# Attention step loop: a PSUM copy of the softmax weights for the message product, with the selector transposes reordered on the TensorEngine

A Trainium2 kernel in raw Bass, reviewed for correctness before it was run.

## The reference

~~~python
import numpy as np
import jax
import jax.numpy as jnp
def _softmax(x, axis=-1):
    return jax.nn.softmax(x, axis=axis)
def _gelu(x):
    return jax.nn.gelu(x, approximate=True)
def _silu(x):
    return jax.nn.silu(x)
def _sigmoid(x):
    return jax.nn.sigmoid(x)
def _layernorm(x, axis=-1, eps=1e-05):
    m = jnp.mean(x, axis=axis, keepdims=True)
    v = jnp.var(x, axis=axis, keepdims=True)
    return (x - m) / jnp.sqrt(v + eps)
def _scatter_add(tgt, idx, src, axis=0):
    return tgt.at[idx].add(src)
def _segment_sum(src, seg, n):
    return jax.ops.segment_sum(src, seg, n)
kernel_name = 'mk_gnn_preln_d2_gnn_r8_ce20ba'
def setup_inputs(seed: int=0):
    np.random.seed(seed)
    _w = jnp.asarray
    def _rec_inputs():
        import jax
        import jax.numpy as jnp
        _gk = jax.random.key(seed)
        x = -0.0003713 + 1 * jax.random.normal(jax.random.fold_in(_gk, 1), (6250, 128), jnp.float32)
        src = jax.random.randint(jax.random.fold_in(_gk, 2), (100000,), 0, 6250, jnp.int32)
        dst = jnp.minimum((6250 * jax.random.uniform(jax.random.fold_in(_gk, 3), (100000,)) ** 2.0).astype(jnp.int32), 49999)
        _o = jnp.argsort(dst, stable=True)
        src = src[_o]
        dst = dst[_o]
        edge_attr_128 = 5.93493e-05 + 1.00006 * jax.random.normal(jax.random.fold_in(_gk, 11), (100000, 128), jnp.float32)
        return (x, src, dst, edge_attr_128)
    x, src, dst, edge_attr_128 = _rec_inputs()
    def _L0_gnn_setup():
        import jax, jax.numpy as jnp
        import numpy as np
        N_NODES = 12500
        N_EDGES = 75000
        D_NODE = 128
        D_EDGE = 128
        HIDDEN = 128
        LN_EPS = 1e-05
        key = jax.random.key(seed)
        ks = jax.random.split(key, 12)
        x = jax.random.normal(ks[0], (N_NODES, D_NODE), dtype=jnp.float32)
        edge_index = jax.random.randint(ks[1], (2, N_EDGES), 0, N_NODES, dtype=jnp.int64)
        edge_attr = jax.random.normal(ks[2], (N_EDGES, D_EDGE), dtype=jnp.float32)
        in_dim = D_NODE + D_EDGE
        s1 = 1.0 / np.sqrt(in_dim)
        s2 = 1.0 / np.sqrt(HIDDEN)
        W1 = jax.random.uniform(ks[3], (in_dim, HIDDEN), minval=-s1, maxval=s1, dtype=jnp.float32)
        b1 = jax.random.uniform(ks[4], (HIDDEN,), minval=-s1, maxval=s1, dtype=jnp.float32)
        W2 = jax.random.uniform(ks[5], (HIDDEN, HIDDEN), minval=-s2, maxval=s2, dtype=jnp.float32)
        b2 = jax.random.uniform(ks[6], (HIDDEN,), minval=-s2, maxval=s2, dtype=jnp.float32)
        W3 = jax.random.uniform(ks[7], (HIDDEN, D_NODE), minval=-s2, maxval=s2, dtype=jnp.float32)
        b3 = jax.random.uniform(ks[8], (D_NODE,), minval=-s2, maxval=s2, dtype=jnp.float32)
        ln_w = jnp.ones((D_NODE,), dtype=jnp.float32)
        ln_b = jnp.zeros((D_NODE,), dtype=jnp.float32)
        return {'x': x, 'edge_index': edge_index, 'edge_attr': edge_attr, 'W1': W1, 'b1': b1, 'W2': W2, 'b2': b2, 'W3': W3, 'b3': b3, 'ln_w': ln_w, 'ln_b': ln_b}
    _L0_gnn_all = _L0_gnn_setup()
    _L0_gnn_in = {k: v for k, v in _L0_gnn_all.items() if k in ('W1', 'b1', 'W2', 'b2', 'W3', 'b3', 'ln_w', 'ln_b')}
    del _L0_gnn_all
    def _L1_gnn_setup():
        import jax, jax.numpy as jnp
        import numpy as np
        N, E, D, H, L, FF = (6250, 62500, 128, 8, 2, 512)
        HD = D // H
        def _layernorm(x, g, b):
            mu = jnp.mean(x, axis=-1, keepdims=True)
            var = jnp.mean(jnp.square(x - mu), axis=-1, keepdims=True)
            return (x - mu) * jax.lax.rsqrt(var + 1e-05) * g + b
        def _forward(edge_index, x, Wq, bq, Wk, bk, Wv, bv, Wo, bo, Wpos, bpos, Wdeg, bdeg, ln1_g, ln1_b, ln2_g, ln2_b, W1, b1, W2, b2):
            n = x.shape[0]
            loops = jnp.arange(n, dtype=edge_index.dtype)
            src = jnp.concatenate([edge_index[0], loops])
            dst = jnp.concatenate([edge_index[1], loops])
            scale = np.float32(np.sqrt(HD))
            for l in range(L):
                xn = _layernorm(x, ln1_g[l], ln1_b[l])
                deg = jax.ops.segment_sum(jnp.ones_like(src, dtype=x.dtype), src, num_segments=n)
                deg = (deg - deg.mean()) / (jnp.std(deg, ddof=1) + 1e-06)
                pos = xn @ Wpos[l] + bpos[l] + deg[:, None] * Wdeg[l][0] + bdeg[l]
                xp = xn + pos
                q = (xp @ Wq[l] + bq[l]).reshape(n, H, HD)
                k = (xp @ Wk[l] + bk[l]).reshape(n, H, HD)
                v = (xp @ Wv[l] + bv[l]).reshape(n, H, HD)
                att = jnp.einsum('ehd,ehd->eh', q[dst], k[src]) / scale
                att = jnp.nan_to_num(jnp.clip(att, -50.0, 50.0), nan=0.0, posinf=50.0, neginf=-50.0)
                m = jax.ops.segment_max(att, dst, num_segments=n)
                ex = jnp.exp(att - m[dst])
                s = jax.ops.segment_sum(ex, dst, num_segments=n)
                alpha = ex / (s[dst] + 1e-16)
                msg = (v[src] * alpha[:, :, None]).reshape(-1, D)
                aggr = jax.ops.segment_sum(msg, dst, num_segments=n)
                x = x + (aggr @ Wo[l] + bo[l])
                h = jax.nn.gelu(_layernorm(x, ln2_g[l], ln2_b[l]) @ W1[l] + b1[l], approximate=False)
                x = x + (h @ W2[l] + b2[l])
            return x
        key = jax.random.key(seed)
        ks = jax.random.split(key, 16)
        inp = {'x': jax.random.normal(ks[0], (N, D), jnp.float32), 'edge_index': jax.random.randint(ks[1], (2, E), 0, N, jnp.int32)}
        def w(k, shape, fan_in):
            return jax.random.normal(k, shape, jnp.float32) / np.float32(np.sqrt(fan_in))
        inp['Wq'] = w(ks[2], (L, D, D), D)
        inp['Wk'] = w(ks[3], (L, D, D), D)
        inp['Wv'] = w(ks[4], (L, D, D), D)
        inp['Wo'] = w(ks[5], (L, D, D), D)
        inp['Wpos'] = w(ks[6], (L, D, D), D)
        inp['Wdeg'] = w(ks[7], (L, 1, D), 1)
        inp['W1'] = w(ks[8], (L, D, FF), D)
        inp['W2'] = w(ks[9], (L, FF, D), FF)
        for name, shape in [('bq', (L, D)), ('bk', (L, D)), ('bv', (L, D)), ('bo', (L, D)), ('bpos', (L, D)), ('bdeg', (L, D)), ('ln1_b', (L, D)), ('ln2_b', (L, D)), ('b1', (L, FF)), ('b2', (L, D))]:
            inp[name] = jnp.zeros(shape, jnp.float32)
        inp['ln1_g'] = jnp.ones((L, D), jnp.float32)
        inp['ln2_g'] = jnp.ones((L, D), jnp.float32)
        return inp
    _L1_gnn_all = _L1_gnn_setup()
    _L1_gnn_in = {k: v for k, v in _L1_gnn_all.items() if k in ('Wq', 'bq', 'Wk', 'bk', 'Wv', 'bv', 'Wo', 'bo', 'Wpos', 'bpos', 'Wdeg', 'bdeg', 'ln1_g', 'ln1_b', 'ln2_g', 'ln2_b', 'W1', 'b1', 'W2', 'b2')}
    del _L1_gnn_all
    return {'x': x, 'src': src, 'dst': dst, 'edge_attr_128': edge_attr_128, 'L0_gnn_W1': _L0_gnn_in['W1'], 'L0_gnn_b1': _L0_gnn_in['b1'], 'L0_gnn_W2': _L0_gnn_in['W2'], 'L0_gnn_b2': _L0_gnn_in['b2'], 'L0_gnn_W3': _L0_gnn_in['W3'], 'L0_gnn_b3': _L0_gnn_in['b3'], 'L0_gnn_ln_w': _L0_gnn_in['ln_w'], 'L0_gnn_ln_b': _L0_gnn_in['ln_b'], 'L1_gnn_Wq': _L1_gnn_in['Wq'], 'L1_gnn_bq': _L1_gnn_in['bq'], 'L1_gnn_Wk': _L1_gnn_in['Wk'], 'L1_gnn_bk': _L1_gnn_in['bk'], 'L1_gnn_Wv': _L1_gnn_in['Wv'], 'L1_gnn_bv': _L1_gnn_in['bv'], 'L1_gnn_Wo': _L1_gnn_in['Wo'], 'L1_gnn_bo': _L1_gnn_in['bo'], 'L1_gnn_Wpos': _L1_gnn_in['Wpos'], 'L1_gnn_bpos': _L1_gnn_in['bpos'], 'L1_gnn_Wdeg': _L1_gnn_in['Wdeg'], 'L1_gnn_bdeg': _L1_gnn_in['bdeg'], 'L1_gnn_ln1_g': _L1_gnn_in['ln1_g'], 'L1_gnn_ln1_b': _L1_gnn_in['ln1_b'], 'L1_gnn_ln2_g': _L1_gnn_in['ln2_g'], 'L1_gnn_ln2_b': _L1_gnn_in['ln2_b'], 'L1_gnn_W1': _L1_gnn_in['W1'], 'L1_gnn_b1': _L1_gnn_in['b1'], 'L1_gnn_W2': _L1_gnn_in['W2'], 'L1_gnn_b2': _L1_gnn_in['b2']}
def reference(x, src, dst, edge_attr_128, L0_gnn_W1, L0_gnn_b1, L0_gnn_W2, L0_gnn_b2, L0_gnn_W3, L0_gnn_b3, L0_gnn_ln_w, L0_gnn_ln_b, L1_gnn_Wq, L1_gnn_bq, L1_gnn_Wk, L1_gnn_bk, L1_gnn_Wv, L1_gnn_bv, L1_gnn_Wo, L1_gnn_bo, L1_gnn_Wpos, L1_gnn_bpos, L1_gnn_Wdeg, L1_gnn_bdeg, L1_gnn_ln1_g, L1_gnn_ln1_b, L1_gnn_ln2_g, L1_gnn_ln2_b, L1_gnn_W1, L1_gnn_b1, L1_gnn_W2, L1_gnn_b2):
    import jax
    import jax.numpy as jnp
    def _L0_gnn_ref(x, edge_index, edge_attr, W1, b1, W2, b2, W3, b3, ln_w, ln_b):
        import jax, jax.numpy as jnp
        import numpy as np
        N_NODES = 12500
        N_EDGES = 75000
        D_NODE = 128
        D_EDGE = 128
        HIDDEN = 128
        LN_EPS = 1e-05
        col = edge_index[1]
        agg = jax.ops.segment_sum(edge_attr, col, num_segments=x.shape[0])
        h = jnp.concatenate([x, agg], axis=-1)
        h = jax.nn.relu(h @ W1 + b1)
        h = jax.nn.relu(h @ W2 + b2)
        h = h @ W3 + b3
        mu = jnp.mean(h, axis=-1, keepdims=True)
        var = jnp.mean(jnp.square(h - mu), axis=-1, keepdims=True)
        h = (h - mu) * jax.lax.rsqrt(var + LN_EPS) * ln_w + ln_b
        return h
    def _L1_gnn_ref(x, edge_index, Wq, bq, Wk, bk, Wv, bv, Wo, bo, Wpos, bpos, Wdeg, bdeg, ln1_g, ln1_b, ln2_g, ln2_b, W1, b1, W2, b2):
        import jax, jax.numpy as jnp
        import numpy as np
        N, E, D, H, L, FF = (6250, 62500, 128, 8, 2, 512)
        HD = D // H
        def _layernorm(x, g, b):
            mu = jnp.mean(x, axis=-1, keepdims=True)
            var = jnp.mean(jnp.square(x - mu), axis=-1, keepdims=True)
            return (x - mu) * jax.lax.rsqrt(var + 1e-05) * g + b
        def _forward(edge_index, x, Wq, bq, Wk, bk, Wv, bv, Wo, bo, Wpos, bpos, Wdeg, bdeg, ln1_g, ln1_b, ln2_g, ln2_b, W1, b1, W2, b2):
            n = x.shape[0]
            loops = jnp.arange(n, dtype=edge_index.dtype)
            src = jnp.concatenate([edge_index[0], loops])
            dst = jnp.concatenate([edge_index[1], loops])
            scale = np.float32(np.sqrt(HD))
            for l in range(L):
                xn = _layernorm(x, ln1_g[l], ln1_b[l])
                deg = jax.ops.segment_sum(jnp.ones_like(src, dtype=x.dtype), src, num_segments=n)
                deg = (deg - deg.mean()) / (jnp.std(deg, ddof=1) + 1e-06)
                pos = xn @ Wpos[l] + bpos[l] + deg[:, None] * Wdeg[l][0] + bdeg[l]
                xp = xn + pos
                q = (xp @ Wq[l] + bq[l]).reshape(n, H, HD)
                k = (xp @ Wk[l] + bk[l]).reshape(n, H, HD)
                v = (xp @ Wv[l] + bv[l]).reshape(n, H, HD)
                att = jnp.einsum('ehd,ehd->eh', q[dst], k[src]) / scale
                att = jnp.nan_to_num(jnp.clip(att, -50.0, 50.0), nan=0.0, posinf=50.0, neginf=-50.0)
                m = jax.ops.segment_max(att, dst, num_segments=n)
                ex = jnp.exp(att - m[dst])
                s = jax.ops.segment_sum(ex, dst, num_segments=n)
                alpha = ex / (s[dst] + 1e-16)
                msg = (v[src] * alpha[:, :, None]).reshape(-1, D)
                aggr = jax.ops.segment_sum(msg, dst, num_segments=n)
                x = x + (aggr @ Wo[l] + bo[l])
                h = jax.nn.gelu(_layernorm(x, ln2_g[l], ln2_b[l]) @ W1[l] + b1[l], approximate=False)
                x = x + (h @ W2[l] + b2[l])
            return x
        return _forward(edge_index, x, Wq, bq, Wk, bk, Wv, bv, Wo, bo, Wpos, bpos, Wdeg, bdeg, ln1_g, ln1_b, ln2_g, ln2_b, W1, b1, W2, b2)
    edge_index = jnp.stack([src, dst])
    h = jnp.maximum(_layernorm(x, axis=-1), 0.0)
    x = x + _L0_gnn_ref(h, edge_index, edge_attr_128, L0_gnn_W1, L0_gnn_b1, L0_gnn_W2, L0_gnn_b2, L0_gnn_W3, L0_gnn_b3, L0_gnn_ln_w, L0_gnn_ln_b)
    h = jnp.maximum(_layernorm(x, axis=-1), 0.0)
    x = x + _L1_gnn_ref(h, edge_index, L1_gnn_Wq, L1_gnn_bq, L1_gnn_Wk, L1_gnn_bk, L1_gnn_Wv, L1_gnn_bv, L1_gnn_Wo, L1_gnn_bo, L1_gnn_Wpos, L1_gnn_bpos, L1_gnn_Wdeg, L1_gnn_bdeg, L1_gnn_ln1_g, L1_gnn_ln1_b, L1_gnn_ln2_g, L1_gnn_ln2_b, L1_gnn_W1, L1_gnn_b1, L1_gnn_W2, L1_gnn_b2)
    return x
_drawn_inputs = setup_inputs
def setup_inputs(seed=0):
    import zlib
    import numpy as np
    out = dict(_drawn_inputs(seed))
    spreads = {'L0_gnn_ln_w': (1.0, 0.2),
     'L0_gnn_ln_b': (0.0, 0.1),
     'L1_gnn_bq': (0.0, 0.1),
     'L1_gnn_bk': (0.0, 0.1),
     'L1_gnn_bv': (0.0, 0.1),
     'L1_gnn_bo': (0.0, 0.1),
     'L1_gnn_bpos': (0.0, 0.1),
     'L1_gnn_bdeg': (0.0, 0.1),
     'L1_gnn_ln1_g': (1.0, 0.2),
     'L1_gnn_ln1_b': (0.0, 0.1),
     'L1_gnn_ln2_g': (1.0, 0.2),
     'L1_gnn_ln2_b': (0.0, 0.1),
     'L1_gnn_b1': (0.0, 0.1),
     'L1_gnn_b2': (0.0, 0.1)}
    factors = {}
    for name, (base, spread) in spreads.items():
        noise = np.random.default_rng([zlib.crc32(name.encode()), seed]).standard_normal(out[name].shape)
        drawn = base * np.exp(spread * noise) if base else spread * noise
        out[name] = jnp.asarray(drawn.astype(out[name].dtype))
    for name, factor in factors.items():
        out[name] = (out[name] * factor).astype(out[name].dtype)
    return out
~~~

## The kernel before

This version passed the check below.

Parts that the change does not touch are left out, as marked.

~~~python
from contextlib import ExitStack
import concourse.bass as bass
from concourse import mybir
ALU = mybir.AluOpType
ACT = mybir.ActivationFunctionType
AX_X = mybir.AxisListType.X
F32 = mybir.dt.float32
BF16 = mybir.dt.bfloat16
I32 = mybir.dt.int32
ENGINE = mybir.EngineType
P = 128
N, E, D = 6250, 100000, 128
HEADS, HD, LAYERS, FF = 8, 16, 2, 512
MW = D + HEADS
EPS = 1e-5
CLIP = 50.0
SUM_GUARD = 1e-16 * 1.9287498e-22
NT = -(-N // P)
NPAD = NT * P
LAST_ROWS = N - (NT - 1) * P
CLAMPED = "the step tables are clamped to this range where they are built"
SHIFT = 7
RSQRT_SEED = float(0x5F3759DF)
NEWTON = 3
AT_EDGES = 128
AT_TILES = -(-E // AT_EDGES)
QUAD, QUADS = 4, 16
BODY = QUAD * QUADS
AT_MOST = AT_TILES + NT - 1
AT_BODIES = -(-AT_MOST // BODY)
AT_STEPS = AT_BODIES * BODY
AT_QUADS = AT_BODIES * QUADS
KV_SLOTS = 32
KV_QUADS = KV_SLOTS // QUAD
HALVES = BODY // KV_SLOTS
SEL_SLOTS = 8
SELT_SLOTS = 4
GROUP = 4
ES_SUB = 4
ES_EDGES = P * ES_SUB
ES_TILES = -(-E // ES_EDGES)
ES_SLOTS = 4
ES_BODIES = -(-(ES_TILES + NT - 1) // (2 * ES_SLOTS))
ES_ROUNDS = 2 * ES_BODIES
ES_STEPS = ES_ROUNDS * ES_SLOTS
ES_DONE = ES_STEPS - ES_SLOTS
assert ES_DONE >= ES_TILES + NT - 1
POOL_ODD = 0
DVE_SLOTS = ((0, 1), (1,))
DVE_BODY = 3
ACT_SLOTS = 2
ACT_FIRST = ES_SLOTS - ACT_SLOTS
HIST_ROWS = 125
HIST_COLS = E // HIST_ROWS
HIST_ROUND = -(-HIST_COLS // ES_ROUNDS)
HIST_PAD = HIST_ROUND * ES_ROUNDS
UNIT, BUFS = 4, 4
UNITS = -(-NT // UNIT)
UPS = FF // P
X_SLOTS = 6
X_LOAD, X_STATS, X_SCALE = 14, 16, 17
assert X_SCALE + UNITS <= ES_BODIES - 1
UNIT_WORDS = 5 * UNIT * D + UNIT * FF
assert UNIT * P <= 512 and NT == (UNITS - 1) * UNIT + 1
DUO = 2
DUOS = -(-NT // DUO)
FULL = DUOS - 1
assert NT == FULL * DUO + 1
SPAN = QUADS // 2
ARENA = (2 * KV_SLOTS * D + (SEL_SLOTS * QUAD + QUAD + SELT_SLOTS * QUAD) * P + 2 * QUAD * D + 2 * QUAD * (MW + 3 * HEADS)
         + UNIT * (4 * D + 2 * P + FF + 3 * D))
LAG = 3
UPDATE_SLOT = 1
TWICE = 2
HALF = SPAN * QUAD
ALONE = HALF - TWICE
HALF_SHIFT = HALF.bit_length() - 1
assert HALF == KV_SLOTS == 1 << HALF_SHIFT and HALVES == 2 and FULL % TWICE == 0
SHARE_HALVES = FULL
MOST_ALONE = AT_TILES
MOST_FULL = AT_TILES - 1
# ... lines 82 to 98 left out
def gnn_kernel(nc, A, out):
    x, src, dst, edge_attr = A["x"], A["src"], A["dst"], A["edge_attr_128"]
    ES = Table(0, "es", ES_EDGES, ES_TILES, ES_STEPS, False)
    AT = Table(1, "at", AT_EDGES, AT_TILES, AT_STEPS, True)
    TABLES = (ES, AT)
    ctx = ExitStack()
    with ctx:
        ctx.enter_context(nc.allow_non_contiguous_dma(reason="columns of indices and of small parameters"))
        def sb(name, shape, dt=F32):
            return ctx.enter_context(nc.sbuf_tensor(name, shape, dt))
        def sem(name):
            return ctx.enter_context(nc.semaphore(name))
        def sems(name, n):
            return [sem(f"{name}{i}") for i in range(n)]
        def dram(name, shape, dt=F32):
            return nc.dram_tensor(name, shape, dt).ap()
# ... lines 115 to 121 left out
        q_all = sb("queries", [P, NT, D])
        agg = sb("aggregate", [P, NT, MW])
        iota_n = sb("iota_n", [P, P])
        ident = sb("ident", [P, P])
# ... lines 126 to 151 left out
        norm_stat = [sb(f"norm_stat{b}", [P, 6, UNIT]) for b in range(BUFS)]
        att_s = [sb(f"att_self{b}", [P, 6, UNIT * HEADS]) for b in range(BUFS)]
        arena = sb("arena", [P, ARENA])
        bank = ctx.enter_context(nc.psum_tensor("bank", [P, 8, 512], F32))
# ... lines 156 to 163 left out
        FAMILIES = 4
# ... lines 165 to 235 left out
        prod = area.take(2 * QUAD * D).rearrange("p (k j d) -> p k j d", k=2, j=QUAD)
        msg = area.take(2 * QUAD * MW).rearrange("p (k j c) -> p k j c", k=2, j=QUAD)
        att = area.take(2 * 3 * QUAD * HEADS).rearrange("p (k i c) -> p k i c", k=2, i=3)
        upd = []
        attention_words = area.used[0]
# ... lines 241 to 325 left out
        LOAD_PARTS = 10
        WL_LOADS = LAYERS * (3 + 1 + 1 + 1 + 1 + 3 + 7 + 1 + 2)
# ... lines 328 to 439 left out
        def dve_prepare(dve):
# ... lines 441 to 454 left out
            dve.tensor_copy(tile_iota, iota_i[:, 0:P])
            link(dve, dve.tensor_copy(hist_iota, iota_i[:, 0:P].unsqueeze(2).to_broadcast([P, P, HIST_ROUND])))
            dve_steps(dve, ES)
            dve_done(dve, ES, 0, ES.chunks)
# ... lines 459 to 473 left out
        START_BANK, TILE_BANK = 4, 5
# ... lines 475 to 515 left out
        AHEAD_BANK = 2
        FAR, SHARED, SECOND = 2000.0, 4000.0, 4100.0
        NULL_STEP = float(AT.steps - 1)
# ... lines 519 to 541 left out
        def dve_count_steps(dve):
# ... lines 543 to 549 left out
            dve.tensor_tensor(second, AT.step_id, AT.off, ALU.is_gt)
            link(dve, dve.tensor_tensor(lower, AT.ftile.unsqueeze(1).to_broadcast([P, n, k]),
                                        iota_n[:, 1:NT].unsqueeze(2).to_broadcast([P, n, k]), ALU.is_lt))
            link(dve, dve.tensor_tensor(second, second, AT.ftile, ALU.mult))
            dve.tensor_reduce(counts[:, 0:n], lower, AX_X, ALU.add)
            link(dve, dve.tensor_tensor(same, second.unsqueeze(1).to_broadcast([P, FULL, k]),
                                        odd_tiles.to_broadcast([P, FULL, k]), ALU.is_equal))
            dve.tensor_reduce(counts[:, n:n + FULL], same, AX_X, ALU.add).then_inc(s_pairs, 1)
        def pe_count_steps(pe):
            pe.wait_ge(s_pairs, 2)
            pe.matmul(bank[:, AHEAD_BANK, 0:NT - 1 + FULL], ones_f[:, :], counts[:, :], start=True, stop=True).then_inc(s_ahead, 1)
        def dve_order_steps(dve, part):
# ... lines 562 to 565 left out
            def rows(a, n=DUOS):
                return a.unsqueeze(1).to_broadcast([P, n, a.shape[1]])
            def columns(a, n=DUOS):
                return a.unsqueeze(2).to_broadcast([P, a.shape[1], n])
            less, share = (g_[:, 0:DUOS * DUOS].rearrange("p (u v) -> p u v", u=DUOS) for g_ in grid)
            if part == 0:
# ... lines 572 to 624 left out
        QS = 1.0 / float(HD) ** 0.5
        W_BANK, REL_BANK, SRC_BANK, DEG_BANK = 1, 3, 1, 7
        SUM_AT = (0, 64)
        REL_CHUNKS = (range(0, 4), range(4, AT.step_chunks))
        def dve_weights(dve, n):
            if n == 0:
                dve.wait_ge(s_wl, 16 * WL_LOADS)
                for l in range(LAYERS):
# ... lines 633 to 635 left out
                    for i, k in enumerate((1, 2, 4)):
                        last = dve.tensor_copy(bc_l[l][:, i, :], c[:, k:k + 1].to_broadcast([P, P]))
                    last.then_inc(s_wprep, 1)
            if n == 1:
# ... lines 640 to 699 left out
        def pe_steps(pe, T):
            pe.wait_ge(s_steps, T.no + 1)
            last = pe.matmul(small(T, 0), tri, T.ones_steps[:, :, 1], start=True, stop=T.chunks == 1, skip_group_check=True)
            for c in range(T.chunks - 1):
                last = pe.matmul(small(T, 0)[:, c + 1:], ones_b, T.ones_steps[:, c:c + 1, 1].to_broadcast([P, T.chunks - 1 - c]),
                                 start=False, stop=c == T.chunks - 2, skip_group_check=True)
            last.then_inc(s_incl, 1)
# ... lines 707 to 823 left out
        STOPS = tuple(range(2, 29))
# ... lines 825 to 924 left out
        def dve_edge_sums(dve):
# ... lines 926 to 928 left out
            def low_one_hots(m, h):
                return dve.tensor_tensor(oh_lo[h], hist_iota[0:HIST_ROWS, :, :],
                                         codes_of(src_lo, m).unsqueeze(1).to_broadcast([HIST_ROWS, P, HIST_ROUND]), ALU.is_equal)
            def high_one_hots(m, h):
                return dve.tensor_tensor(oh_hi[h], tile_iota[0:HIST_ROWS, 0:NT].unsqueeze(1).to_broadcast([HIST_ROWS, HIST_ROUND, NT]),
                                         codes_of(src_hi, m).unsqueeze(2).to_broadcast([HIST_ROWS, HIST_ROUND, NT]), ALU.is_equal)
            def select(m, h, s):
                if not (isinstance(m, int) and m < 2):
                    dve.wait_ge(es_summed, (m - 2) * ES_SLOTS + s + 1)
                dve.tensor_tensor(es_sel[:, h, s, :, :], iota_n[:, :].unsqueeze(1).to_broadcast([P, ES_SUB, P]),
                                  es_dst[:, bass.ds(m * ES_SLOTS + s, 1), :].rearrange("p s j -> p (s j)").unsqueeze(2)
                                  .to_broadcast([P, ES_SUB, P]), ALU.is_equal).then_inc(es_sel_dve, 1)
            def body(i, first, last):
                _, tiles = nc.values_load_multi_w_load_instructions(
# ... lines 943 to 1021 left out
        SELF = ("prod", "logit", "number", "clip", "att", "self")
# ... lines 1023 to 1029 left out
        TRANSFERS = {"loaded": 1, "saved": 1, "kept": 1, "out": 2}
# ... lines 1031 to 1106 left out
        def pool_dense(pool):
# ... lines 1108 to 1113 left out
            def add_row(u, o, a, row):
                pool.tensor_tensor(o[u.b][:, 0:u.t, :], a[u.b][:, 0:u.t, :], row.to_broadcast([P, u.t, D]), ALU.add
                                   ).then_inc(unit_sem("pool", u), 1)
            def mlp_step(a, c, d, e):
# ... lines 1118 to 1129 left out
                if c:
                    pool.wait_ge(*done("act", "z1", c))
                    pool.tensor_tensor(z[c.b][:, 0:c.t, :], z[c.b][:, 0:c.t, :], rows_0[:, 1:2, :].to_broadcast([P, c.t, D]), ALU.mult
                                       ).then_inc(unit_sem("pool", c), 1)
            return mlp_step
# ... lines 1135 to 1183 left out
        def act_dense(act):
# ... lines 1185 to 1196 left out
            def exp(u):
                act.wait_ge(*done("dve", "att", u))
                act.activation(u.nodes(agg, D, MW), att_s[u.b][:, 2, 0:u.t * HEADS].rearrange("p (t h) -> p t h", h=HEADS),
                               ACT.Exp).then_inc(unit_sem("act", u), 1)
            def free(u):
                if u.again:
# ... lines 1203 to 1230 left out
        def dve_dense(dve):
# ... lines 1232 to 1256 left out
            def loop_logits(u):
                rows, n = qkv[u.b][:, 0:u.t, :], u.t * HEADS
                raw, number, logit = (att_s[u.b][:, i, 0:n] for i in range(3))
                dve.wait_ge(*done("dve", f"qkv{u.t - 1}", u))
                count(u, dve.tensor_tensor(z[u.b][:, 0:u.t, :], rows[:, :, 0:D], rows[:, :, D:2 * D], ALU.mult))
                dve.wait_ge(*done("dve", "prod", u))
                count(u, dve.tensor_reduce(raw, z[u.b][:, 0:u.t, :].rearrange("p t (h c) -> p (t h) c", h=HEADS), AX_X, ALU.add))
                dve.wait_ge(*done("dve", "logit", u))
                count(u, dve.tensor_tensor(number, raw, raw, ALU.is_equal))
# ... lines 1266 to 1268 left out
            def loop_messages(u):
                rows = qkv[u.b][:, 0:u.t, :]
                dve.wait_ge(*done("act", "exp", u))
                count(u, dve.tensor_tensor(u.nodes(agg).rearrange("p t (h c) -> p t h c", h=HEADS),
                                           rows[:, :, 2 * D:3 * D].rearrange("p t (h c) -> p t h c", h=HEADS),
                                           u.nodes(agg, D, MW).unsqueeze(3).to_broadcast([P, u.t, HEADS, HD]), ALU.mult))
            def mlp_step(a, c, d, e):
                if d:
                    dve.wait_ge(*done("pool", "x1", d))
                    stats(d, 2, xo)
                if c:
                    dve.wait_ge(*done("pe", "o", c))
                    count(c, dve.tensor_tensor(xob[c.b][:, 0:c.t, :], from_bank(c), rows_0[:, 0:1, :].to_broadcast([P, c.t, D]), ALU.add))
                    dve.wait_ge(*done("dve", "o", c))
                    stats(c, 1, xob)
# ... lines 1284 to 1302 left out
        SLOT = {"sums": UPDATE_SLOT, "x1": 2,
# ... lines 1304 to 1308 left out
        GAPS, PE_GAPS = 9, 2
        GAP = {"guard": (SLOT["sums"], 8), "inverse": (SLOT["sums"] + 1, 0), "an": (SLOT["sums"] + 1, 1),
               "stats0": (SLOT["x"] + 1, 8), "stats1": (SLOT["y"] + 1, 4),
               "qkv0": (14, 0), "qkv1": (14, 1), "prod": (14, 2), "logit": (14, 3), "clip": (14, 4), "att": (14, 5),
               "weights": (15, 0), "self": (15, 1)}
        STAT_HOPS = 5 + 3 * NEWTON
        BEHIND = {5: 9, 6: 10, 7: 11, 8: 12, 9: 13, 12: 14, 13: 15}
        assert sorted(BEHIND.values()) == list(range(SPAN + 1, 2 * SPAN))
        UPDATE_TRANSFERS = {"x1": (0, 1), "kept": (1, 1), "out": (2, 0)}
        UPDATE_UNITS, UPDATE_TILES, UPDATE_BANKS = (FULL - 1, 1, 1), (DUO, DUO, 1), ((6, 7), (0, 1), (2, 3))
        WHO, SETS, PARTS = ("pe", "act", "dve"), range(3), range(2)
        update_sem = {(who, part, b): sem(f"{who}_{('update', 'project')[part]}{b}") for who in WHO for part in PARTS for b in SETS}
        update_move = {(name, b): sem(f"update_{name}{b}") for name in UPDATE_TRANSFERS for b in SETS}
        class Updated:
# ... lines 1323 to 1342 left out
            def atts(self, i):
                return att_s[self.b][:, i, 0:self.t * HEADS]
            def stats(self, k):
                b = BUFS - 1 if k == 1 and self.b == 0 else self.b
# ... lines 1347 to 1434 left out
        def pe_update(pe, l):
# ... lines 1436 to 1439 left out
            def node_product(u, weights, acts, row, *plus):
                o = u.bank(1)
                pe.matmul(o, ones_f[0:1, :], row.unsqueeze(1).to_broadcast([1, u.t, D]), start=True, stop=True)
                for a in plus:
                    pe.matmul(o, ident[:, :], a, start=False, stop=True, skip_group_check=True)
# ... lines 1445 to 1492 left out
        def act_update(act, l):
# ... lines 1494 to 1507 left out
            def stages(r, u):
# ... lines 1509 to 1527 left out
                if u.more:
# ... lines 1529 to 1533 left out
                    if r == SLOT["exp"]:
                        act.wait_ge(*u.done("dve", "att"))
                        act.activation(u.atts(5), u.atts(2), ACT.Exp).then_inc(u.sem("act", 1), 1)
            return stages
        def dve_update(dve, l):
            def count(u, ins, part=1):
                ins.then_inc(u.sem("dve", part), 1)
            def heads(a):
                return a.rearrange("p t (h c) -> p t h c", h=HEADS)
            def per_head(a, u):
                return a.rearrange("p (t h) -> p t h", h=HEADS).unsqueeze(3).to_broadcast([P, u.t, HEADS, HD])
            def stats(u, k, rows, hop):
                mean_var, (var_eps, root, part, shift), halves = u.stats(k)
# ... lines 1547 to 1560 left out
                    dve.wait_ge(*u.done("dve", f"var{k}"))
                    count(u, dve.tensor_scalar(root.bitcast(I32), var_eps.bitcast(I32), -0.5, RSQRT_SEED, ALU.mult, ALU.add), k)
                for n in range(NEWTON):
                    if hop == 4 + 3 * n:
                        dve.wait_ge(*u.done("dve", f"root{k}_{n - 1}" if n else f"seed{k}"))
                        count(u, dve.scalar_tensor_tensor(out=part, in0=root, scalar=-0.5, in1=root, op0=ALU.mult, op1=ALU.mult), k)
                    if hop == 5 + 3 * n:
                        dve.wait_ge(*u.done("dve", f"square{k}_{n}"))
                        count(u, dve.tensor_tensor(part, part, var_eps, ALU.mult), k)
                    if hop == 6 + 3 * n:
                        dve.wait_ge(*u.done("dve", f"ratio{k}_{n}"))
                        count(u, dve.scalar_tensor_tensor(out=root, in0=part, scalar=1.5, in1=root, op0=ALU.add, op1=ALU.mult), k)
                if hop == 4 + 3 * NEWTON:
                    dve.wait_ge(*u.done("dve", f"root{k}_{NEWTON - 1}"))
                    count(u, dve.scalar_tensor_tensor(out=shift, in0=mean_var[:, :, 0], scalar=-1.0, in1=root, op0=ALU.mult, op1=ALU.mult), k)
            def project(u, t):
                if t == 0 and u.again:
                    dve.wait_ge(*u.moved("out", 1))
                    dve.sem_inc(Z.turn, 1)
                dve.wait_ge(*u.done("pe", f"qkv{t}"))
                count(u, dve.scalar_tensor_tensor(out=u["qkv"][:, t, :], in0=wdeg_bc[l + 1][:, :], scalar=u.degree()[:, t:t + 1],
                                                  in1=bank[:, UPDATE_BANKS[u.b][(t + 1) % 2], 0:3 * D], op0=ALU.mult, op1=ALU.add))
            def loop(u, at):
                rows = u["qkv"]
                raw, number, logit = (u.atts(i) for i in range(3))
                for t in range(u.t):
                    if at == GAP[f"qkv{t + DUO - u.t}"]:
                        project(u, t)
                if at == GAP["prod"]:
                    dve.wait_ge(*u.done("dve", f"qkv{u.t - 1}"))
                    count(u, dve.tensor_tensor(u["zn"], rows[:, :, 0:D], rows[:, :, D:2 * D], ALU.mult))
                if at == GAP["logit"]:
                    dve.wait_ge(*u.done("dve", "prod"))
                    count(u, dve.tensor_reduce(raw, u["zn"].rearrange("p t (h c) -> p (t h) c", h=HEADS), AX_X, ALU.add))
                if at == GAP["clip"]:
                    dve.wait_ge(*u.done("dve", "logit"))
                    count(u, dve.tensor_tensor(number, raw, raw, ALU.is_equal))
                    count(u, dve.tensor_scalar(logit, raw, -CLIP, CLIP, ALU.max, ALU.min))
                if at == GAP["att"]:
                    dve.wait_ge(*u.done("dve", "clip"))
                    count(u, dve.tensor_tensor(logit, logit, number, ALU.mult))
                if at == GAP["weights"]:
                    dve.wait_ge(*u.done("act", "exp"))
                    count(u, dve.tensor_copy(u.nodes(agg, D, MW), u.atts(5).rearrange("p (t h) -> p t h", h=HEADS)))
                if at == GAP["self"]:
                    dve.wait_ge(*u.done("act", "exp"))
                    count(u, dve.tensor_tensor(heads(u.nodes(agg)), heads(u["qkv"][:, :, 2 * D:3 * D]), per_head(u.atts(5), u), ALU.mult))
            def weighted(u, at):
                if at == GAP["guard"]:
                    count(u, dve.tensor_scalar(u.atts(3).rearrange("p (t h) -> p t h", h=HEADS), u.nodes(agg, D, MW), SUM_GUARD, None, ALU.add), 0)
                if at == GAP["inverse"]:
                    dve.wait_ge(*u.done("dve", "guard"))
                    count(u, dve.reciprocal(u.atts(4), u.atts(3)), 0)
                if at == GAP["an"]:
                    if u.again:
                        dve.wait_ge(*u_before(u).done("pe", "up0"))
                        dve.sem_inc(Z.turn, 1)
                    dve.wait_ge(*u.done("dve", "inverse"))
                    count(u, dve.tensor_tensor(heads(u["z"]), heads(u.nodes(agg)), per_head(u.atts(4), u), ALU.mult), 0)
            def stages(r, u, gap):
                at = (r, gap)
                if u.more:
                    loop(u, at)
                weighted(u, at)
                for k, rows, ready in ((0, "x", "x"), (1, "y", "y")):
                    hop = (r - GAP[f"stats{k}"][0]) * GAPS + gap - GAP[f"stats{k}"][1]
                    if 0 <= hop < STAT_HOPS and (k == 0 or u.more):
                        if hop == 0:
                            dve.wait_ge(*u.done("act", ready))
                        stats(u, k, u[rows], hop)
            return stages
        class Attention:
            def __init__(self):
                self.kv_in = sems("kv_loaded", KV_QUADS)
                self.idx = sem("idx_staged")
                self.turn = sem("gather_turn")
                self.sel = sem("sel_ready")
                self.dist = sem("dist_ready")
                self.selt = sem("selt_ready")
                self.selt_sb = sem("selt_copied")
                self.qe = sem("q_spread")
                self.prod = sem("prod_ready")
                self.att = sem("att_chain")
                self.logit = sem("logits_ready")
                self.ex = sem("exp_ready")
                self.msg = sem("msg_ready")
                self.sum = sem("summed")
                self.added = sem("added")
        Z = Attention()
        ATT_BANK = ((0, 1), (2, 3), 4)
        def sums_of(j):
            return bank[:, ATT_BANK[2] + j // 2, j % 2 * 256:j % 2 * 256 + MW]
        def run_bodies(eng, body):
            for i in range(LAG + 1):
                body(i, i == 0, False)
            with eng.Fori(LAG + 1, AT_BODIES - 1) as i:
                body(i, False, False)
            body(AT_BODIES - 1, False, True)
        def gathers(r):
            return QUAD - TWICE if r == QUADS - 1 else QUAD
        def gathered(bodies, r):
            per_body = [sum(gathers(q) for q in range(r % KV_QUADS, n, KV_QUADS)) for n in (r + 1, QUADS)]
            return 16 * (per_body[0] + bodies * per_body[1])
        def pool_attention(pool, l):
            k0 = l * AT_QUADS
            def body(i, first, last):
                for r in range(QUADS):
                    slot = r % (KV_QUADS)
                    k = i * QUADS + r
                    if not (first and r < KV_QUADS):
                        pool.wait_ge(Z.msg, k0 + k - KV_QUADS + 1)
                    half = r * QUAD // KV_SLOTS
                    if slot == 0:
                        pool.wait_ge(Z.idx, (k0 // QUADS + i) * HALVES + half + 1)
                    pool.sem_inc(Z.turn, 1)
                    for j in range(gathers(r)):
                        n = slot * QUAD + j
                        pool.indirect_dma_start(kv[:, n, :], None, kv_dram[l], bass.IndirectOffsetOnAxis(idx_stage[:, half % 2, n:n + 1], 0)
                                                ).then_inc(Z.kv_in[slot], 16)
            run_bodies(pool, body)
        def sp_attention(sp, l):
            update = Updates(sp, l, sp_update(sp, l))
            def body(i, first, last):
                for r in range(QUADS):
                    update(i, r)
            run_bodies(sp, body)
            update.rest()
        def act_attention(act, l):
            k0 = l * AT_QUADS
            update = Updates(act, l, act_update(act, l))
            def select(k, r, step, first):
                if not first:
                    act.wait_ge(Z.sel, (k0 + k))
                for j in range(QUAD):
                    m = act.activation(dist[:, j, :], iota_n[:, :], ACT.Abs, bias=at_negdst[:, bass.ds(step + j, 1)])
                m.then_inc(Z.dist, 1)
                act.wait_ge(Z.dist, k0 + k + 1)
                if not (isinstance(k, int) and k < SEL_SLOTS):
                    act.wait_ge(Z.sum, (k0 + k - SEL_SLOTS + 1) * QUAD)
                act.activation(sel[:, r % SEL_SLOTS, :, :], dist, ACT.Relu, scale=-1.0, bias=1.0).then_inc(Z.sel, 1)
            def copy_t(k, r):
                act.wait_ge(Z.selt, k0 + k + 1)
                if not (isinstance(k, int) and k < SELT_SLOTS):
                    act.wait_ge(Z.qe, k0 + k - SELT_SLOTS + 1)
                act.activation(sel_t[:, r % SELT_SLOTS, :, :], bank[:, ATT_BANK[0][r % 2], :].rearrange("p (j e) -> p j e", j=QUAD),
                               ACT.Copy).then_inc(Z.selt_sb, 1)
            def body(i, first, last):
                for r in range(QUADS):
                    k = i * QUADS + r
                    if not (last and r + 3 >= QUADS):
                        copy_t(k + 3, r + 3)
                    if not (last and r + 5 >= QUADS):
                        select(k + 5, r + 5, (i * QUADS + r + 5) * QUAD, False)
                    act.wait_ge(Z.logit, k0 + k + 1)
                    if not (first and r < 2):
                        act.wait_ge(Z.sum, (k0 + k - 1) * QUAD)
                    act.activation(msg[:, r % 2, :, D:MW], att[:, r % 2, 2, :].rearrange("p (j h) -> p j h", j=QUAD),
                                   ACT.Exp).then_inc(Z.ex, 1)
                    update(i, r)
            select(0, 0, 0, True)
            select(1, 1, QUAD, False)
            for n in range(3):
                copy_t(n, n)
                select(n + 2, n + 2, (n + 2) * QUAD, False)
            run_bodies(act, body)
            update.rest()
        def pe_attention(pe, l):
            k0 = l * AT_QUADS
            update = Updates(pe, l, pe_update(pe, l))
            def transposes(k, r):
                pe.wait_ge(Z.sel, k0 + k + 1)
                if not (isinstance(k, int) and k < 2):
                    pe.wait_ge(Z.selt_sb, k0 + k - 1)
                for j in range(QUAD):
                    m = pe.transpose(bank[:, ATT_BANK[0][r % 2], j * P:(j + 1) * P], sel[:, r % SEL_SLOTS, j, :], ident[:, :])
                m.then_inc(Z.selt, 1)
            def load_tiles(step, n):
                _, tiles = nc.values_load_multi_w_load_instructions(
                    at_nt[0:1, bass.ds(step, n)], engines=(ENGINE.PE,), min_val=0, max_val=NT - 1,
                    skip_runtime_bounds_check_because=CLAMPED)
                return tiles
            def spread(k, r, tiles):
                pe.wait_ge(Z.selt_sb, k0 + k + 1)
                if not (isinstance(k, int) and k < 2):
                    pe.wait_ge(Z.prod, k0 + k - 1)
                for j in range(QUAD):
                    m = pe.matmul(bank[:, ATT_BANK[1][r % 2], j * D:(j + 1) * D], sel_t[:, r % SELT_SLOTS, j, :],
                                  q_all[:, bass.ds(tiles[j], 1), :].rearrange("p t d -> p (t d)"), start=True, stop=True)
                m.then_inc(Z.qe, 1)
            def sums(k, r):
                pe.wait_ge(Z.msg, k0 + k + 1)
                for j in range(QUAD):
                    if j % 2 == 0 and not (isinstance(k, int) and k < 1):
                        pe.wait_ge(Z.added, (k0 + k - 1) * QUAD + j + 2)
                    pe.matmul(sums_of(j), sel[:, r % SEL_SLOTS, j, :], msg[:, r % 2, j, :],
                              start=True, stop=True).then_inc(Z.sum, 1)
            def body(i, first, last):
                for r in range(QUADS):
                    k = i * QUADS + r
                    if r % GROUP == 0:
                        ahead = load_tiles((k + 2) * QUAD, (min(GROUP, QUADS - 2 - r) if last else GROUP) * QUAD)
                    if not (last and r + 4 >= QUADS):
                        transposes(k + 4, r + 4)
                    if not (last and r + 2 >= QUADS):
                        spread(k + 2, r + 2, ahead[r % GROUP * QUAD:])
                    update(i, r, 0)
                    if not (first and r == 0):
                        sums(k - 1, (r - 1) % QUADS)
                    update(i, r, 1)
            for n in range(4):
                transposes(n, n)
            begin = load_tiles(0, 2 * QUAD)
            for n in range(2):
                spread(n, n, begin[n * QUAD:])
            run_bodies(pe, body)
            sums(AT_QUADS - 1, QUADS - 1)
            update.rest()
        def dve_attention(dve, l):
            k0 = l * AT_QUADS
            update = Updates(dve, l, dve_update(dve, l))
            def load_tiles(step, n):
                _, tiles = nc.values_load_multi_w_load_instructions(
                    at_nt[0:1, bass.ds(step, n)], engines=(ENGINE.DVE,), min_val=0, max_val=NT - 1,
                    skip_runtime_bounds_check_because=CLAMPED)
                return tiles
            def add(k, j, tile):
                dve.wait_ge(Z.sum, (k0 + k) * QUAD + j // 2 * 2 + 2)
                if not (isinstance(k, int) and k * QUAD + j == 0):
                    dve.wait_ge(Z.added, (k0 + k) * QUAD + j)
                a = agg[:, bass.ds(tile, 1), :].rearrange("p t c -> p (t c)")
                dve.tensor_tensor(a, sums_of(j), a, ALU.add).then_inc(Z.added, 1)
            def weigh(k, r):
                dve.wait_ge(Z.ex, k0 + k + 1)
                if not (isinstance(k, int) and k < 2):
                    dve.wait_ge(Z.sum, (k0 + k - 1) * QUAD)
                s = r * QUAD % KV_SLOTS
                dve.tensor_tensor(msg[:, r % 2, :, 0:D].rearrange("p j (h c) -> p j h c", h=HEADS),
                                  kv[:, s:s + QUAD, D:2 * D].rearrange("p j (h c) -> p j h c", h=HEADS),
                                  msg[:, r % 2, :, D:MW].unsqueeze(3).to_broadcast([P, QUAD, HEADS, HD]), ALU.mult).then_inc(Z.msg, 1)
            def stage_indices(i, half):
                dve.tensor_copy(idx_stage[:, half % 2, :], at_src[:, bass.ds(i * BODY + half * KV_SLOTS, KV_SLOTS)]).then_inc(Z.idx, 1)
            def stage_first():
                for half in range(2):
                    stage_indices(0, half)
            def body(i, first, last):
                for r in range(QUADS):
                    k = i * QUADS + r
                    a = att[:, r % 2, :, :]
                    s = r * QUAD % KV_SLOTS
                    dve.wait_ge(Z.qe, k0 + k + 1)
                    dve.wait_ge(Z.kv_in[s // QUAD], gathered(k0 // QUADS + i, r))
                    dve.tensor_tensor(prod[:, r % 2, :, :], bank[:, ATT_BANK[1][r % 2], :].rearrange("p (j d) -> p j d", j=QUAD),
                                      kv[:, s:s + QUAD, 0:D], ALU.mult).then_inc(Z.prod, 1)
                    update(i, r, 0)
                    if (r + 1) % KV_QUADS == 0 and not (last and r // KV_QUADS + 2 >= HALVES):
                        stage_indices(i, r // KV_QUADS + 2)
                    if r % 2 == 0 and not (first and r < 2):
                        tiles = load_tiles((k - 2) * QUAD, 2 * QUAD)
                    def join(j):
                        if not (first and r < 2):
                            add(k - 2, j, tiles[r % 2 * QUAD + j])
                    join(0)
                    update(i, r, 1)
                    dve.wait_ge(Z.prod, k0 + k + 1)
                    dve.tensor_reduce(a[:, 0, :], prod[:, r % 2, :, :].rearrange("p j (h c) -> p (j h) c", h=HEADS), AX_X,
                                      ALU.add).then_inc(Z.att, 1)
                    update(i, r, 2)
                    if not (first and r == 0):
                        weigh(k - 1, (r - 1) % QUADS)
                    update(i, r, 3)
                    join(1)
                    update(i, r, 4)
                    dve.wait_ge(Z.att, 3 * (k0 + k) + 1)
                    dve.tensor_tensor(a[:, 1, :], a[:, 0, :], a[:, 0, :], ALU.is_equal).then_inc(Z.att, 1)
                    dve.tensor_scalar(a[:, 2, :], a[:, 0, :], -CLIP, CLIP, ALU.max, ALU.min).then_inc(Z.att, 1)
                    update(i, r, 5)
                    join(2)
                    update(i, r, 6)
                    dve.wait_ge(Z.att, 3 * (k0 + k) + 3)
                    dve.tensor_tensor(a[:, 2, :], a[:, 2, :], a[:, 1, :], ALU.mult).then_inc(Z.logit, 1)
                    update(i, r, 7)
                    join(3)
                    update(i, r, 8)
            if l == 0:
                stage_first()
            run_bodies(dve, body)
            weigh(AT_QUADS - 1, QUADS - 1)
            tiles = load_tiles(AT_STEPS - 2 * QUAD, 2 * QUAD)
            for n, tile in enumerate(tiles):
                add(AT_QUADS - 2 + n // QUAD, n % QUAD, tile)
            if l + 1 < LAYERS:
                stage_first()
            update.rest()
        @block.vector
        def _(dve):
            dve_prepare(dve)
            dve_edge_sums(dve)
            dve.wait_ge(s_w0, 16 * W0_LOADS)
            dve.wait_ge(x_norm, UNITS)
            run_units(dve, dve_dense(dve), dve_between)
            dve.wait_ge(s_nt_in, 16)
            dve.wait_ge(s_order, 2)
            dense_done(dve)
            for l in range(LAYERS):
                dve_attention(dve, l)
                update_done(dve, l)
        @block.sync
        def _(sp):
            sp_prepare(sp)
            sp_edge_sums(sp)
            sp.wait_ge(es_added, ES_DONE)
            sp.wait_ge(hist_mm, ES_ROUNDS)
            run_units(sp, sp_dense(sp), sp_between)
            sp.wait_ge(s_nt_in, 16)
            sp.wait_ge(s_order, 2)
            dense_done(sp)
            for l in range(LAYERS):
                sp_attention(sp, l)
                update_done(sp, l)
        @block.scalar
        def _(act):
            act_prepare(act)
            act_edge_sums(act)
            act.wait_ge(s_w0, 16 * W0_LOADS)
            act.wait_ge(es_added, ES_DONE)
            act.wait_ge(hist_mm, ES_ROUNDS)
            act.wait_ge(x_norm, UNITS)
            run_units(act, act_dense(act))
            dense_done(act)
            for l in range(LAYERS):
                act_attention(act, l)
# ... lines 1892 to 1921 left out
_INS = ["x", "src", "dst", "edge_attr_128"] + [f"L0_gnn_{k}" for k in ("W1", "b1", "W2", "b2", "W3", "b3", "ln_w", "ln_b")] + [
    f"L1_gnn_{k}" for k in ("Wq", "bq", "Wk", "bk", "Wv", "bv", "Wo", "bo", "Wpos", "bpos", "Wdeg", "bdeg", "ln1_g", "ln1_b",
                            "ln2_g", "ln2_b", "W1", "b1", "W2", "b2")]
def kernel(**inputs):
# ... lines 1926 to 1930 left out
    for name in _INS:
        a = _np.ascontiguousarray(inputs[name])
        arrays[f"in_{name}_dram"] = a
        args[name] = nc.dram_tensor(f"in_{name}_dram", a.shape, mybir.dt.from_np(a.dtype), kind="ExternalInput").ap()
    out = nc.dram_tensor("out_0_dram", (N, D), F32, kind="ExternalOutput").ap()
# ... lines 1936 to 1939 left out
~~~

## The change

The message product on the VectorEngine used to read the exponentials back from the last columns of `msg` in SBUF, so both its inputs came from SBUF. The change has the ScalarEngine write the exponentials a second time, into the first 32 columns of whichever transpose bank has just been emptied. The VectorEngine then takes one operand from SBUF and one from PSUM. To keep that bank free until the weights have been consumed, the TensorEngine issues the transposes for step k+4 after the sums of step k-1 instead of at the start of the step.

~~~diff
--- before.py
+++ after.py
@@ -1649,8 +1649,10 @@
         Z = Attention()
         ATT_BANK = ((0, 1), (2, 3), 4)
         def sums_of(j):
             return bank[:, ATT_BANK[2] + j // 2, j % 2 * 256:j % 2 * 256 + MW]
+        def weights_of(r):
+            return bank[:, ATT_BANK[0][(r + 1) % 2], 0:QUAD * HEADS].rearrange("p (j h) -> p j h", j=QUAD)
         def run_bodies(eng, body):
             for i in range(LAG + 1):
                 body(i, i == 0, False)
             with eng.Fori(LAG + 1, AT_BODIES - 1) as i:
@@ -1713,8 +1715,9 @@
                         select(k + 5, r + 5, (i * QUADS + r + 5) * QUAD, False)
                     act.wait_ge(Z.logit, k0 + k + 1)
                     if not (first and r < 2):
                         act.wait_ge(Z.sum, (k0 + k - 1) * QUAD)
+                    act.activation(weights_of(r), att[:, r % 2, 2, :].rearrange("p (j h) -> p j h", j=QUAD), ACT.Exp)
                     act.activation(msg[:, r % 2, :, D:MW], att[:, r % 2, 2, :].rearrange("p (j h) -> p j h", j=QUAD),
                                    ACT.Exp).then_inc(Z.ex, 1)
                     update(i, r)
             select(0, 0, 0, True)
@@ -1758,15 +1761,15 @@
                 for r in range(QUADS):
                     k = i * QUADS + r
                     if r % GROUP == 0:
                         ahead = load_tiles((k + 2) * QUAD, (min(GROUP, QUADS - 2 - r) if last else GROUP) * QUAD)
-                    if not (last and r + 4 >= QUADS):
-                        transposes(k + 4, r + 4)
                     if not (last and r + 2 >= QUADS):
                         spread(k + 2, r + 2, ahead[r % GROUP * QUAD:])
                     update(i, r, 0)
                     if not (first and r == 0):
                         sums(k - 1, (r - 1) % QUADS)
+                    if not (last and r + 4 >= QUADS):
+                        transposes(k + 4, r + 4)
                     update(i, r, 1)
             for n in range(4):
                 transposes(n, n)
             begin = load_tiles(0, 2 * QUAD)
@@ -1795,9 +1798,9 @@
                     dve.wait_ge(Z.sum, (k0 + k - 1) * QUAD)
                 s = r * QUAD % KV_SLOTS
                 dve.tensor_tensor(msg[:, r % 2, :, 0:D].rearrange("p j (h c) -> p j h c", h=HEADS),
                                   kv[:, s:s + QUAD, D:2 * D].rearrange("p j (h c) -> p j h c", h=HEADS),
-                                  msg[:, r % 2, :, D:MW].unsqueeze(3).to_broadcast([P, QUAD, HEADS, HD]), ALU.mult).then_inc(Z.msg, 1)
+                                  weights_of(r).unsqueeze(3).to_broadcast([P, QUAD, HEADS, HD]), ALU.mult).then_inc(Z.msg, 1)
             def stage_indices(i, half):
                 dve.tensor_copy(idx_stage[:, half % 2, :], at_src[:, bass.ds(i * BODY + half * KV_SLOTS, KV_SLOTS)]).then_inc(Z.idx, 1)
             def stage_first():
                 for half in range(2):
~~~

## The check

The check is the build for the chip, then a run in the instruction-level simulator with its race detector on. The run must end, and the outputs must be finite and agree with the reference within bounds. The ways it can end:

A. it passes
B. a data race: two accesses to the same memory (SBUF, PSUM or DRAM) that nothing orders, a PSUM bank conflict among them
C. a semaphore race: a wait that different increments can meet, or an increment or clear that is not ordered with a wait and can change what the wait sees
D. deadlock or hang: instructions wait on each other for ever, whether the build finds the cycle, the simulator stops, or the run times out
E. NaN or inf turns up in an output or on the way
F. wrong values: finite, but they differ from the reference by more than the check allows
G. a read of memory that was never written or still holds another tile's data, or an access out of bounds
H. the build refuses the kernel: no space, an operand or instruction that the hardware rules do not allow, or a check of the builder such as low-precision accumulation
I. the chip stops the program with an error

## The review, before the run

**Bank rotation (highest risk).** `weights_of(r)` for step k lies in bank (k+1)%2. Transposes(m) and `copy_t(m)` use bank m%2. The order needed in one bank is transposes(k+3), copy_t(k+3), weights(k), weigh(k), transposes(k+5).
- transposes(k+3) to copy_t(k+3): `act.wait_ge(Z.selt, k0 + k + 1)` inside `copy_t`. ACT issues `copy_t(k + 3, r + 3)` before the weights of the same step.
- weights(k) to weigh(k): `Z.ex` is raised by the second Exp, issued after the PSUM Exp on the same in-order engine. `select` already uses this pattern, where only the last of four Abs raises `Z.dist`.
- weigh(k) to transposes(k+5): PE step k+1 now runs `sums(k)` first, which waits `Z.msg >= k0+k+1`. Without the move this edge would be missing.
- The index agrees across the wrap: DVE calls `weigh(k - 1, (r - 1) % QUADS)`, and r=15 gives bank 0 on both sides.

**Ends of the run.** At k=0 there are no sums, but transposes(4) goes to bank 0 and weights(0) to bank 1. Transposes(5) follows sums(0). In the last body no transposes follow r=11. There weights(14) reuses the bank of weights(12), and `act.wait_ge(Z.sum, (k0 + k - 1) * QUAD)` implies sums(12), hence weigh(12). Weights(15) and weights(13) are ordered the same way.

**Other users of banks 0 and 1.** `UPDATE_BANKS` gives them to update set 1, a single unit. `Updates` is not shown; that unit should belong to `update.rest()`, which PE enters after `sums(AT_QUADS-1, ...)` has waited for the final `Z.msg`. The next layer's transposes come later on PE, and its first weights follow copy_t(3).

**Deadlock.** PE step k: spread(k+2) needs copy_t(k+2) from ACT step k-1 and prod(k). Sums(k-1) needs weigh(k-1) in DVE step k, which needs ex(k-1). Transposes(k+4) needs select(k+4) and copy_t(k+2), both in ACT step k-1. ACT step k-1 needs transposes(k+2) and sums(k-3), both in PE step k-2. Every edge points backwards.

At the start, the prologue issues transposes 0–3 and selects 0–4, so transposes(4) and copy_t(3) are satisfied. An update wait placed between spread and sums could already not depend on step k+1, because that needs sums(k-1). Moving the transposes therefore adds no cycle there.

**Counts.** No increment is added or removed. `Z.selt`, `Z.selt_sb`, `Z.ex`, `Z.msg` and `Z.sum` keep their per-step totals.

**`sel` reuse.** select(k+12) waits for sums(k+4), which PE issues after transposes(k+4). Safe.

**Operands.** The PSUM write is fp32, 32 columns in one bank, viewed as [P,4,8] to match `att`. The product has one SBUF and one PSUM input, within the one-PSUM-tensor limit the Trainium skill gives in "PSUM — Partial Sum Buffer". The ScalarEngine write leaves the written bits alone; the next transposes overwrite without relying on old contents, as before. Nothing is read before it is written.

**Numerics.** Both activations apply the same Exp to the same input in fp32. The denominators still come from `msg[:, :, D:MW]`.

**Least trusted place.** `copy_t(k+3)` reads a bank that the next PSUM Exp writes, both on ACT. In ordinary steps `act.wait_ge(Z.dist, ...)` in `select(k+5)` falls between them and proves the copy finished. In the last body, r=11 and r=12 have a `copy_t` but no `select`, and the `Z.logit` and `Z.sum` waits do not imply copy_t(14) or copy_t(15).

This is a write after a read on one strict-FIFO engine, so the data should be safe. A detector that demands a semaphore even there would report it. The existing `act.wait_ge(Z.sel, (k0 + k))` guard on `dist` protects exactly this kind of reuse, which keeps the suspicion alive. In-order reads on ACT make acceptance more likely.

Chances: A 0.60, B 0.28, C 0.01, D 0.03, E 0.01, F 0.02, G 0.02, H 0.02, I 0.01.

Forecast: A.

## The result

The version failed with a data race.

~~~text
RaceCondition: Single-core race (core 0)
WRITE(bank) without proper synchronization with prior op READ(bank) which is Activation instruction #2837, but this WRITE is only synchronized with Activation instructions through #2835.
Prior Instruction I-23591 : ACT Activation wait:S[q_spread]>=203 out=[dt.float32@arena_set+13824:[[23808, 128], [1, 512]]] in=[dt.float32@bank_set:[[4096, 128], [1, 512]], 0, 1, 0] func=ActivationFunctionType.Copy  update:S[selt_copied]++1
Current Instruction I-23594 : ACT Activation wait:S[summed]>=808 out=[dt.float32@bank_set:[[4096, 128], [1, 32]]] in=[dt.float32@arena_set+17120:[[23808, 128], [1, 32]], 0, 1, 0] func=ActivationFunctionType.Exp 
~~~

## The repair

A later version passed the same check. Against the failing version:

~~~diff
--- before.py
+++ after.py
@@ -1710,18 +1710,20 @@
                 for r in range(QUADS):
                     k = i * QUADS + r
                     if not (last and r + 3 >= QUADS):
                         copy_t(k + 3, r + 3)
                     if not (last and r + 5 >= QUADS):
                         select(k + 5, r + 5, (i * QUADS + r + 5) * QUAD, False)
                     act.wait_ge(Z.logit, k0 + k + 1)
                     if not (first and r < 2):
                         act.wait_ge(Z.sum, (k0 + k - 1) * QUAD)
+                    if last and r + 5 >= QUADS:
+                        act.wait_ge(Z.selt_sb, k0 + min(k + 4, AT_QUADS))
                     act.activation(weights_of(r), att[:, r % 2, 2, :].rearrange("p (j h) -> p j h", j=QUAD), ACT.Exp)
                     act.activation(msg[:, r % 2, :, D:MW], att[:, r % 2, 2, :].rearrange("p (j h) -> p j h", j=QUAD),
                                    ACT.Exp).then_inc(Z.ex, 1)
                     update(i, r)
             select(0, 0, 0, True)
             select(1, 1, QUAD, False)
             for n in range(3):
                 copy_t(n, n)
                 select(n + 2, n + 2, (n + 2) * QUAD, False)
~~~

## Why

The fault lies between two activations on the ScalarEngine. `copy_t` reads a whole transpose bank, and the new `act.activation(weights_of(r), ..., ACT.Exp)` writes the first 32 columns of the same bank. At the end of the last body, no wait stands between them that covers the read.

**Which trip.** N=6250 and E=100000 give NT=49 and AT_TILES=782. So AT_MOST=830, AT_BODIES=13 and AT_QUADS=208.

- The prior instruction waits `S[q_spread]>=203`. In `copy_t(m)` that wait is `k0 + m - SELT_SLOTS + 1`, so k0+m=206.
- The current instruction waits `S[summed]>=808`, which is `(k0 + k - 1) * QUAD`, so k0+k=203.
- Layer 1 starts at k0=208, so this is layer 0, with k=203 = 12·16+11. That is the last body at r=11, which issues `copy_t(k + 3, r + 3)` with r+3=14.
- `copy_t` at index 14 reads bank 14%2=0. `weights_of(11)` is bank (11+1)%2=0. Both accesses start at offset 0 of the bank, as printed: 512 columns read, then 32 written.

**Why only there.** In an earlier step, `select(k + 5, ...)` sits between the copy and the Exp. Its `act.wait_ge(Z.dist, k0 + k + 1)` waits for Abs activations issued after the copy, so it also proves that the copy has completed. The guard `if not (last and r + 5 >= QUADS)` drops `select` from r=11 onward, while `copy_t` still runs at r=11 and r=12.

The two remaining waits do not replace it.

- `Z.sum>=808` means sums(201), which PE issues in its step 202 after spread(204). That proves copies only through 204.
- `Z.logit` for step 203 comes after weigh(202) on the VectorEngine. It proves the second Exp of step 202, which precedes copy_t(206).
- The first consumer of copy_t(206) is spread(206), in PE step 204, which neither wait reaches.

This agrees with the tool: the copy is Activation instruction #2837, and order is proved only through #2835. What #2836 is cannot be read from the message; most of the ScalarEngine's update code is among the omitted lines.

**The repair.** It adds `act.wait_ge(Z.selt_sb, k0 + min(k + 4, AT_QUADS))` before the PSUM Exp, for `last and r + 5 >= QUADS`. Each copy raises `Z.selt_sb` by one.

- At r=11 the wait is k0+207, which is met exactly when copy_t(206) completes.
- At r=12 it is k0+208, for copy_t(207), which reads bank 1, the bank that `weights_of(12)` writes.
- At r=13 to 15 the `min` holds it at k0+208. These waits are already satisfied and add nothing. Without the `min` they would ask for increments that do not arrive in this layer.

The wait is a real completion order for the write after the read. It restores what `select` supplied elsewhere, so it does more than hide the report. The repair touches nothing else; the reordered transposes and the PSUM operand of the message product stay, and the later version passed with them.

**Not settled.** The result prints one report, for layer 0 at r=11. Nothing printed covers r=12 or layer 1 in the failing run; their exposure is read from the same code. Whether the copied data would actually have been corrupted is not shown.

## On a chip

Nothing shown settles whether the copy would read wrong data on a chip. The Trainium skill, in "PSUM — Partial Sum Buffer", calls the ScalarEngine queue strict FIFO and describes bank collisions between different engines, so this pair on one engine is not that error and harm looks unlikely. In "ScalarE: Activation LUTs" it also says back-to-back ACTIVATEs overlap, and it gives no measurement of a write after a read there.

## The review in hindsight

The review found the exact place: "In the last body, r=11 and r=12 have a `copy_t` but no `select`, and the `Z.logit` and `Z.sum` waits do not imply copy_t(14) or copy_t(15)." It named the cause, gave B a chance of 0.28 and forecast A.

The step that went wrong is "In-order reads on ACT make acceptance more likely." It assumed that the detector takes issue order on one engine as order for a write after a read.

The code spoke against that, and the review cited the line. `act.wait_ge(Z.sel, (k0 + k))` at the head of `select` holds the Abs writes to `dist` until the previous Relu, on the same engine, has finished reading `dist`. That guard is the same hazard class, on the same engine, in a version that passed. With no line closing the suspicion, B was the better forecast.

The bank rotation's edges between engines, and the checks on deadlock and counts, agree with the repaired version passing; at r=11 and r=12 of the last body the edge from copy_t(k+3) to weights(k) rested on issue order alone.

## What to carry to other kernels

When a new write goes into a buffer that the same engine has just read, find the semaphore wait or the explicit drain that proves the read complete; in this check, issue order on the ScalarEngine was not accepted. If that proof comes as a side effect of another routine's wait, look for trips where a guard skips the routine, above all the last body of a software pipeline. Count there what each remaining wait implies, as 808 sums implied copies only through 204.
